# A change to a kernel

A Trainium2 kernel in raw Bass. Each change is traced through the code before it is run; then its result is given, and at the end why.

## The inputs

From the reference program:

~~~python
kernel_name = 'mk_gnn_resnorm_d1_gnn_r8_930787'
_drawn_inputs = setup_inputs
def setup_inputs(seed: int=0):
    np.random.seed(seed)
    _w = jnp.asarray
    def _rec_inputs():
        import jax
        import jax.numpy as jnp
        _gk = jax.random.key(seed)
        x = -0.0003713 + 1 * jax.random.normal(jax.random.fold_in(_gk, 1), (6250, 128), jnp.float32)
        _s = jax.random.randint(jax.random.fold_in(_gk, 2), (100000,), 0, 6250, jnp.int32)
        _d = jax.random.randint(jax.random.fold_in(_gk, 3), (100000,), 0, 6250, jnp.int32)
        _loop = jnp.arange(6250, dtype=jnp.int32)
        src = jnp.concatenate([_s, _d, _loop])
        dst = jnp.concatenate([_d, _s, _loop])
        _o = jnp.argsort(dst, stable=True)
        src = src[_o]
        dst = dst[_o]
        edge_attr_128 = 0.000189758 + 1.00013 * jax.random.normal(jax.random.fold_in(_gk, 11), (206250, 128), jnp.float32)
        return (x, src, dst, edge_attr_128)
    x, src, dst, edge_attr_128 = _rec_inputs()
    def _L0_gnn_setup():
        import jax, jax.numpy as jnp
        import numpy as np
        EPS = 1e-05
        key = jax.random.key(seed)
        ks = jax.random.split(key, 10)
        N, E, D = (12500, 50000, 128)
        H = 2 * D
        x = jax.random.normal(ks[0], (N, D), dtype=jnp.float32)
        edge_index = jax.random.randint(ks[1], (2, E), 0, N, dtype=jnp.int64)
        edge_attr = jax.random.normal(ks[2], (E, D), dtype=jnp.float32)
        s = 1.0 / np.sqrt(D)
        W1 = jax.random.uniform(ks[3], (D, H), jnp.float32, -s, s)
        b1 = jnp.zeros((H,), jnp.float32)
        W2 = jax.random.uniform(ks[4], (H, D), jnp.float32, -1.0 / np.sqrt(H), 1.0 / np.sqrt(H))
        b2 = jnp.zeros((D,), jnp.float32)
        ln_w = jnp.ones((D,), jnp.float32)
        ln_b = jnp.zeros((D,), jnp.float32)
        gn_w = jnp.ones((D,), jnp.float32)
        gn_b = jnp.zeros((D,), jnp.float32)
        gn_ms = jnp.ones((D,), jnp.float32)
        return {'x': x, 'edge_index': edge_index, 'edge_attr': edge_attr, 'W1': W1, 'b1': b1, 'W2': W2, 'b2': b2, 'ln_w': ln_w, 'ln_b': ln_b, 'gn_w': gn_w, 'gn_b': gn_b, 'gn_ms': gn_ms}
    _L0_gnn_all = _L0_gnn_setup()
    _L0_gnn_in = {k: v for k, v in _L0_gnn_all.items() if k in ('W1', 'b1', 'W2', 'b2', 'ln_w', 'ln_b', 'gn_w', 'gn_b', 'gn_ms')}
    del _L0_gnn_all
    return {'x': x, 'src': src, 'dst': dst, 'edge_attr_128': edge_attr_128, 'L0_gnn_W1': _L0_gnn_in['W1'], 'L0_gnn_b1': _L0_gnn_in['b1'], 'L0_gnn_W2': _L0_gnn_in['W2'], 'L0_gnn_b2': _L0_gnn_in['b2'], 'L0_gnn_ln_w': _L0_gnn_in['ln_w'], 'L0_gnn_ln_b': _L0_gnn_in['ln_b'], 'L0_gnn_gn_w': _L0_gnn_in['gn_w'], 'L0_gnn_gn_b': _L0_gnn_in['gn_b'], 'L0_gnn_gn_ms': _L0_gnn_in['gn_ms']}
def setup_inputs(seed=0):
    import zlib
    import numpy as np
    out = dict(_drawn_inputs(seed))
    spreads = {'L0_gnn_b1': (0.0, 0.8),
     'L0_gnn_b2': (0.0, 0.8),
     'L0_gnn_ln_w': (1.0, 0.6),
     'L0_gnn_ln_b': (0.0, 0.8),
     'L0_gnn_gn_w': (1.0, 0.2),
     'L0_gnn_gn_b': (0.0, 0.1),
     'L0_gnn_gn_ms': (1.0, 0.2)}
    factors = {}
    for name, (base, spread) in spreads.items():
        noise = np.random.default_rng([zlib.crc32(name.encode()), seed]).standard_normal(out[name].shape)
        drawn = base * np.exp(spread * noise) if base else spread * noise
        out[name] = jnp.asarray(drawn.astype(out[name].dtype))
    for name, factor in factors.items():
        out[name] = (out[name] * factor).astype(out[name].dtype)
    return out
~~~

## The kernel

This version passes the check below. Parts that the changes do not touch are left out, as marked.

~~~python
from contextlib import ExitStack
import concourse.bass as bass
from concourse import mybir
ALU = mybir.AluOpType
ACT = mybir.ActivationFunctionType
F32 = mybir.dt.float32
F32R = mybir.dt.float32r
BF16 = mybir.dt.bfloat16
I32 = mybir.dt.int32
I16 = mybir.dt.int16
AX_X = mybir.AxisListType.X
P = 128
EPS = 1e-5
SUBS = 4
PER = 6
SUB = P * PER
GROUP = SUBS * SUB
# ... lines 18 to 27 left out
G_WINDOW = 72
G_HALF = G_TILES // 2
PAIR = 2
STRIDE = 16
CHUNK = 250
PAIRS = CHUNK // PAIR
BATCH = 25
BATCHES = PAIRS // BATCH
BP = BATCH + 1
INTER = 2
BLOCKS_B = BP // INTER
MARKED = 3
BANK = 5
BANKS = PAIRS // BANK
# ... lines 42 to 45 left out
DST_SHIFT = 13
# ... lines 47 to 52 left out
KEYS_AT = 12
PARTS = 3
PARTS_AT = (1, 2, 4, 6, 7, 9, 11, 12, 14, 16, 17, 19, 21, 22, 24)
SUMS_AT = ({10: 0, 20: 1}, {5: 2, 15: 3})
# ... lines 57 to 62 stand in the diff
OPS = 4
ACT_TILES = 2
BLOCK = 4
def gnn_kernel(nc, x, src, dst, edge_attr, W1, b1, W2, b2, ln_w, ln_b, gn_w, gn_b, gn_ms, out):
    N, D = x.shape
    E = src.shape[0]
    H = W1.shape[1]
    HC = H // P
    FULL = E // GROUP
    REST = E - FULL * GROUP
    REST_P = REST // PER
    GROUPS = FULL + 1
# ... lines 75 to 77 left out
    CHUNKS = N // CHUNK
    PAIRED = CHUNKS // 2
    EVEN = GROUPS // 32 * 32
    assert D == P and 0 < REST < SUB and REST_P * PER == REST and GROUPS <= 96 and FULL == LEAD + PAIRED * PER_PAIR + GPC + 1
    assert G_REST_E > G_HALF and EVEN < FULL
    assert PARTS == PER // 2 and CHUNKS * CHUNK == N and CHUNKS % 2 == 1 and LEAD == HPC and PIECES[-1][1] == CHUNKS
    PASSES = -(-N // G_WINDOW)
    NT = -(-N // P)
    LAST = N - (NT - 1) * P
    BLOCKS = (NT - 1) // BLOCK
    assert NT % PIECE == 0
    assert BLOCKS * BLOCK == NT - 1 and BLOCKS % 2 == 0
    KEYS = PAIR * NT
    SPAN = 2 * P
    ET = E // SPAN
    SETS = -(-ET // P)
    NPAIR = N // PAIR
    ROWS = E // STRIDE + 1
    LISTED = (ROWS - 1) * STRIDE + P
    assert N <= 1 << DST_SHIFT and 0 < LISTED - E <= P and LISTED % STRIDE == 0 and (ET * SPAN + P) // STRIDE < ROWS and STRIDE == 1 << 4
    listed = nc.dram_tensor("listed", (LISTED,), I32, kind="Internal").ap()
    listed_rows = bass.AP(listed.tensor, 0, [[STRIDE, LISTED // STRIDE], [1, STRIDE]])
    with ExitStack() as ctx:
        def sb(name, shape, dt=F32):
            return ctx.enter_context(nc.sbuf_tensor(name, shape, dt))
        def psum(name, shape, dt=F32):
            return ctx.enter_context(nc.psum_tensor(name, shape, dt))
        def sem(name):
# ... lines 106 to 112 stand in the diff
        KW = KEYS * BP
        pool_m = sb("pool_m", [P, max(2 * NT * D, MARKED * (LW + KW))], BF16)
        mark_lo = [pool_m[:, s * (LW + KW):s * (LW + KW) + LW].rearrange("p (b v r) -> p b v r", v=P, r=INTER)
                   for s in range(MARKED)]
        mark_key = [pool_m[:, s * (LW + KW) + LW:(s + 1) * (LW + KW)].rearrange("p (b v r) -> p b v r", v=KEYS, r=INTER)
                    for s in range(MARKED)]
        x_raw = pool_m[:, 0:2 * NT * D].bitcast(F32)
        xs = x_raw.rearrange("p (t d) -> p t d", d=D)
        behind = pool_m[:, 2 * NT * D:MARKED * (LW + KW)]
        below = behind[:, 0:BELOW * SEARCH * PAIRS].rearrange("p (s v) -> p s v", s=BELOW)
        first_below = behind[:, 0:SETS * PIECES[0][1] * PAIRS].rearrange("p (s v) -> p s v", s=SETS)
        behind_f = behind.bitcast(F32)
        lnstats = behind_f[:, 0:6 * NT].rearrange("p (t s) -> p t s", s=6)
# ... lines 126 to 134 stand in the diff
        rows_f = agg[:, 0:GROUP]
        src_rows = agg[:, GROUP:2 * GROUP].bitcast(I32)
        dst_cols = sb("dst_cols", [P, GROUPS, SUBS * PER], BF16)
        first_of = sb("first_of", [P, SUBS])
        first_gap = sb("first_gap", [P, SUBS])
        place_row = sb("place_row", [P, GROUPS])
# ... lines 141 to 143 left out
        g_edges = edges[:, :, :].rearrange("p s e -> p (s e)")[:, 0:4 * G_HALF * D].rearrange("p (s e) -> p s e", s=4)
        g_onehot = onehot[:, :, :].rearrange("p s e -> p (s e)")[:, 0:2 * G_HALF * G_WINDOW].rearrange(
            "p (s e) -> p s e", s=2)
        hidden = onehot[:, :, :].rearrange("p s e -> p (s e)")[:, 0:2 * HC * CHUNK].rearrange(
            "p (u k n) -> p u k n", u=2, k=HC)
        gelu = behind_f[:, 10 * NT + 6 * CHUNKS:10 * NT + 6 * CHUNKS + 2 * BLOCK * P].rearrange("p (u n) -> p u n", u=2)
        w1 = sb("w1", [P, H])
        w2 = sb("w2", [P, HC, D])
        b1c = sb("b1c", [P, HC])
        par = sb("par", [P, 6])
        B2, LNW, LNB, GNW, GNB, GNM = range(6)
        COVER = 14
        iota_f = sb("iota_f", [P, P])
        prow_i = sb("prow_i", [P, 1], I32)
        prow_f = sb("prow_f", [P, 1])
        pair_i = sb("pair_i", [P, CHUNKS + 2], I32)
        pair_f = sb("pair_f", [P, CHUNKS + 2])
# ... lines 161 to 166 stand in the diff
        row_slot = sb("row_slot", [P, 1], I32)
        first_i = sb("first_i", [P, 1], I32)
# ... lines 169 to 180 stand in the diff
        covered = sb("covered", [P, CHUNKS + 1])
        turned_lo = sb("turned_lo", [P, BATCHES, BP], BF16)
        turned_key = sb("turned_key", [P, BATCHES, BP], BF16)
        ident = sb("ident", [P, P])
# ... lines 185 to 189 left out
        sums = sb("sums", [P, D])
        edge_dst, edge_src = lo_i[:, 0:G_TILES], hi_i[:, 0:G_TILES]
        edge_dst_f = junk[:, 0:G_TILES]
        pass_base = sb("pass_base", [P, 1])
        mv = sb("mv", [P, 2])
        st = sb("st", [P, 24])
        banks = [psum(f"bank{i}", [P, 512]) for i in range(8)]
        cps = banks[0:RING]
        eps = [b[:, 0:D] for b in banks[3:5]]
        turned_sum = [b[:, D:D + SPREAD] for b in banks[3:5]]
        tile_ps, turn_ps, sps = banks[5], banks[6], banks[7]
        KEY0, LO0 = 0, P
        zps = [banks[u][:, :].rearrange("p (k n) -> p k n", k=HC) for u in range(2)]
        hps = [banks[2], banks[3]]
        ops = [banks[4], sps, banks[0], banks[1]]
        TURNS = 4
# ... lines 206 to 211 stand in the diff
        x_loaded = sem("x_loaded")
        x_high = sem("x_high")
        x_split = sem("x_split")
        consts_ready = sem("consts_ready")
        setup = sem("setup")
        base_summed = sem("base_summed")
# ... lines 218 to 220 left out
        pair_row_ready = sem("pair_row_ready")
        below_ready = sem("below_ready")
        below_used = sem("below_used")
        tiles_read = sem("tiles_read")
# ... lines 225 to 241 left out
        pads_ready = sem("pads_ready")
# ... lines 243 to 262 left out
        weights_loaded = sem("weights_loaded")
        params_loaded = sem("params_loaded")
# ... lines 265 to 270 left out
        norm = sem("norm")
# ... lines 272 to 285 left out
        HP = PER // 2 * D
        edge_full = edge_attr[0:FULL * GROUP, :].rearrange("(g s p e) d -> g p s (e d)", s=SUBS, p=P, e=PER)
        edge_rest = edge_attr[FULL * GROUP:E, :].rearrange("(p e) d -> p (e d)", e=PER)
        dst_full = dst[0:FULL * GROUP].rearrange("(g e) -> g e", e=GROUP)
        dst_rest = dst[FULL * GROUP:E].rearrange("(a e) -> a e", a=1)
        src_full = src[0:FULL * GROUP].rearrange("(g e) -> g e", e=GROUP)
        src_rest = src[FULL * GROUP:E].rearrange("(a e) -> a e", a=1)
        G_HD = G_HALF * D
# ... lines 294 to 298 left out
        def column(a):
            return a.rearrange("(p a) -> p a", a=1)
        def load_g_rest(eng, loaded):
            for k in range(2):
                more = min(G_HALF, G_REST_E - k * G_HALF) * D
                eng.dma_start(g_edges[0:G_REST_P, k, :], g_rest[:, k * G_HD:(k + 1) * G_HD]).then_inc(loaded, 16)
                eng.dma_start(g_edges[G_REST_P:G_REST_P + 1, k, 0:more],
                              g_last[:, k * G_HD:k * G_HD + more]).then_inc(loaded, 16)
# ... lines 307 to 316 stand in the diff
                             ).then_inc(edge_loaded[u], 16)
            def load_pair(p, halves):
                for i in range(halves):
                    load(p * PER_PAIR + (LEAD + i // 2), i % 2, SLOT[i],
# ... lines 321 to 323 left out
            with sp.Fori(0, PAIRED) as p:
                load_pair(p, 2 * PER_PAIR)
            load_pair(PAIRED, HPC)
            for k in range(2):
                load(FULL - 1, k, k, 2 * (FULL - 1) + k + 1)
# ... lines 329 to 334 stand in the diff
            def load_group(g, n):
                general(n)
                for k in range(2):
                    sp.dma_start(g_edges[:, k, :], g_full[g, :, k * G_HD:(k + 1) * G_HD]).then_inc(group_loaded, 16)
                for to, a in ((edge_dst, dst), (edge_src, src)):
                    v = a[0:G_FULL * G_GROUP].rearrange("(g p j) -> g p j", p=P, j=G_TILES)
                    sp.dma_start(to[:, :], v[g, :, :]).then_inc(group_loaded, 16)
                for _ in range(4):
                    sp.sem_inc(group_loaded, 16)
            sp.wait_ge(mode_ready, 1)
            with sp.If(sp.value_load(flag_i[0:1, 0:1], min_val=0, max_val=1) > 0):
                with sp.Fori(0, PASSES) as w:
                    with sp.Fori(0, G_FULL) as g:
                        load_group(g, w * G_GROUPS + g)
                    general(w * G_GROUPS + G_FULL)
                    load_g_rest(sp, group_loaded)
                    for to, a in ((edge_dst, dst), (edge_src, src)):
                        whole = a[g_rest0:g_rest0 + G_REST_P * G_TILES].rearrange("(p j) -> p j", j=G_TILES)
                        more = a[g_rest0 + G_REST_P * G_TILES:E].rearrange("(a j) -> a j", a=1)
                        sp.dma_start(to[0:G_REST_P, :], whole).then_inc(group_loaded, 16)
                        sp.dma_start(to[G_REST_P:G_REST_P + 1, 0:G_REST_E], more).then_inc(group_loaded, 16)
            sp.wait_ge(agg_ready, 1)
            sp.dma_start(xs[:, 0:NT - 1, :], x[0:(NT - 1) * P, :].rearrange("(t p) d -> p t d", p=P)
                         ).then_inc(xs_loaded, 16)
            sp.dma_start(xs[0:LAST, NT - 1, :], x[(NT - 1) * P:N, :]).then_inc(xs_loaded, 16)
            out_blocks = out[0:BLOCKS * BLOCK * P, :].rearrange("(k t p) d -> k p t d", p=P, t=2 * BLOCK)
            with sp.Fori(0, BLOCKS // 2) as k:
                sp.wait_ge(out_ready, 2 * (BLOCK - ACT_TILES) * (k + 1))
                sp.wait_ge(act_out_ready, 2 * ACT_TILES * (k + 1))
                sp.dma_start(out_blocks[k, :, :, :], xs[:, bass.ds(k * (2 * BLOCK), 2 * BLOCK), :]
                             ).then_inc(out_stored, 16)
            sp.wait_ge(out_ready, NT - ACT_TILES * BLOCKS)
            sp.dma_start(out[(NT - 1) * P:N, :], xs[0:LAST, NT - 1, :]).then_inc(out_stored, 16)
            sp.wait_ge(out_stored, 16 * (BLOCKS // 2 + 1))
        @block.gpsimd
        def _(pool):
            pool.iota(iota_i[:, :], [[1, P]], base=0, channel_multiplier=0)
            pool.iota(prow_i[:, :], [[0, 1]], base=0, channel_multiplier=1)
            pool.iota(pair_i[:, :], [[PAIR * PAIRS, CHUNKS + 2]], base=0, channel_multiplier=PAIR)
            pool.memset(ones_b[:, :], 1.0)
            pool.memset(ones[:, :], 1.0).then_inc(consts_ready, 1)
            for a, b in PIECES:
                at, to = a * PAIRS, b * PAIRS if b < CHUNKS else NPAIR + 7
                pool.iota(pair_row[:, at:to], [[1, to - at]], base=at, channel_multiplier=0,
                          allow_small_or_imprecise_dtypes=True).then_inc(pair_row_ready, 1)
# ... lines 380 to 382 left out
            def gather_begins(c):
                pool.wait_ge(tile_staged, c + 1)
                pool.sem_inc(gathers_begun, 1)
                pool.indirect_dma_start(begins[0:PAIRS, :], None, listed_rows,
                                        bass.IndirectOffsetOnAxis(tile_slot[0:PAIRS, 0:1], 0)
                                        ).then_inc(begins_loaded, 16)
            def gather_near(c):
                pool.wait_ge(row_staged, c + 1)
                pool.sem_inc(gathers_begun, 1)
# ... lines 392 to 407 stand in the diff
            pool.wait_ge(mode_ready, 1)
            with pool.If(pool.value_load(flag_i[0:1, 0:1], min_val=0, max_val=1) > 0):
                with pool.Fori(0, PASSES * G_GROUPS) as n:
                    pool.wait_ge(group_loaded, (n + 1) * 128)
                    pool.sem_inc(gathers_begun, 1)
                    for j in range(G_TILES):
                        pool.indirect_dma_start(g_edges[:, 2 + j // G_HALF, (j % G_HALF) * D:(j % G_HALF + 1) * D], None, x,
# ... lines 415 to 417 left out
        def _(act):
            act.wait_ge(rows_padded, 1)
            whole = (SETS - 1) * P
            with nc.allow_non_contiguous_dma("a word of each tile"):
                act.dma_start(tile_end_i[:, 0:SETS - 1],
# ... lines 423 to 452 stand in the diff
                nc.scalar.copy(sums[:, :], eps[s]).then_inc(sums_copied, 1)
            def copy_keys(c):
                act.wait_ge(marks_ready, c * BATCHES)
                act.wait_ge(keys_turned, c + 1)
                for at, to in ((LO0, turned_lo), (KEY0, turned_key)):
                    nc.scalar.copy(to[:, :, 0:BATCH], turn_ps[:, at:at + PAIRS].rearrange("p (b n) -> p b n", n=BATCH)
# ... lines 459 to 465 stand in the diff
                                       ).then_inc(keys_ready, 1)
                copy_sums(g, g % GPC)
            def copy_chunk(c, first, at):
                act.wait_ge(chunk_summed, c + 1)
                for k in range(BANKS):
                    act.wait_ge(banks_done, c * BANKS + (k + 1 + CREDIT))
                    nodes = BANK * PAIR
                    nc.scalar.copy(counts[:, :, k * nodes:(k + 1) * nodes].rearrange("p q (i m) -> p q i m", m=PAIR),
                                   cps[k % RING][:, 0:nodes * NT].rearrange("p (i q m) -> p q i m", q=NT, m=PAIR)
                                   ).then_inc(banks_free, 1)
                    if k in at:
                        copy_sums(first + at[k], at[k] % GPC)
# ... lines 478 to 483 left out
            copy_chunk(CHUNKS - 1, FULL - 1 - GPC, SUMS_AT[0])
            copy_sums(FULL - 1, 0)
            copy_sums(FULL, 1)
            act.wait_ge(mode_ready, 1)
            with act.If(act.value_load(flag_i[0:1, 0:1], min_val=0, max_val=1) > 0):
                with act.Fori(0, PASSES * G_GROUPS) as n:
                    act.wait_ge(group_summed, n + 1)
                    nc.scalar.copy(sums[0:G_WINDOW, :], eps[0][0:G_WINDOW, :]).then_inc(group_copied, 1)
            act.wait_ge(weights_loaded, 16 * (2 + HC))
            def relu(u, count):
                act.wait_ge(z_ready, count)
                for c in range(HC):
                    nc.scalar.activation(hidden[:, u, c, :], zps[u][:, c, 0:CHUNK], ACT.Relu,
                                         bias=b1c[:, c:c + 1]).then_inc(hidden_ready, 1)
# ... lines 498 to 501 left out
            for k, (a, b) in enumerate(((st[:, 4:5], turn_ps[:, 1:2]), (st[:, 9:10], st[:, 9:10]))):
                act.wait_ge(root_in, k + 1)
                nc.scalar.activation(a, b, ACT.Sqrt, bias=st[:, 21:22]).then_inc(root_out, 1)
# ... lines 505 to 516 left out
            activate(BLOCKS, 0, BLOCKS - 1, LAST)
# ... lines 518 to 520 left out
            with act.Fori(0, BLOCKS // OPS) as k:
                for u in range(OPS):
                    for t in range(ACT_TILES):
                        at = bass.ds(k * (OPS * BLOCK) + (u * BLOCK + t), 1)
                        yt = xs[:, at, :].rearrange("p a d -> p (a d)")
                        nc.scalar.activation(yt, yt, ACT.Identity, scale=rstd[:, at], bias=lnmean_act[:, at]
                                             ).then_inc(act_out_ready, 1)
        @block.tensor
        def _(pe):
            def search(piece):
                a, b = PIECES[piece]
                for i in range(SETS):
                    n = piece * SETS + i
                    pe.wait_ge(below_ready, n + 1)
                    for c in range(a, b):
                        of = first_below[:, i] if piece == 0 else below[:, n % BELOW]
                        last = nc.tensor.matmul(tile_ps[0:PAIRS, c:c + 1], of[:, (c - a) * PAIRS:(c - a + 1) * PAIRS],
                                                ones_b[:, :], start=(n == 0 and c == 0), stop=(i == SETS - 1),
# ... lines 539 to 544 stand in the diff
                             ident[0:GROUPS, 0:GROUPS], start=True, stop=True, skip_group_check=True)
            nc.tensor.matmul(sps[0:1, P:P + GROUPS], first_of[0:GROUPS, 0:1], ident[0:GROUPS, 0:GROUPS],
                             start=False, stop=True, skip_group_check=True).then_inc(base_summed, 1)
            rows = rows_f.rearrange("g (s p e) -> g s p e", s=SUBS, e=PER)
            for t in range(SUBS * PER):
                k, s, j = t // HALF, t % HALF // (PER // 2), t % (PER // 2)
                last = nc.tensor.transpose(banks[t // PER][:, t % PER * GROUPS:(t % PER + 1) * GROUPS],
                                           rows[0:GROUPS, s, :, k * (PER // 2) + j], ident[0:GROUPS, 0:GROUPS])
                if t % PER == PER - 1:
                    last.then_inc(turned, 1)
            def sum_half(u, s, k, subs=SUBS, part=None):
                oh = onehot[:, u % PLACES, :].rearrange("p (j w) -> p j w", w=WINDOW)
                for j in range(PER // 2) if part is None else (part,):
                    for b in range(subs):
                        t = b * (PER // 2) + j
                        last = nc.tensor.matmul(eps[s][b * WINDOW:(b + 1) * WINDOW, :], oh[:, t, :],
                                                edges[:, u, t * D:(t + 1) * D], start=(k == 0 and j == 0),
# ... lines 562 to 580 left out
                        if k == 0 and g > 0:
                            turn_sums(g - 1, (g - 1) % GPC)
            def turn_keys(c):
                pe.wait_ge(keys_made, c + 1)
# ... lines 585 to 594 stand in the diff
            def count_chunk(c, p, odd, halves, keys=True):
                first = p * PER_PAIR + LEAD
                for k in range(BANKS):
                    b = k // BPB
# ... lines 599 to 602 left out
                    for i in range(BANK):
                        n = (k % BPB) * BANK + i
                        last = nc.tensor.matmul(cps[k % RING][:, i * KEYS:(i + 1) * KEYS],
                                                mark_lo[b % MARKED][:, n // INTER, :, n % INTER],
                                                mark_key[b % MARKED][:, n // INTER, :, n % INTER],
# ... lines 608 to 633 left out
            pe.wait_ge(x_split, NT // PIECE)
# ... lines 635 to 639 left out
            pe.wait_ge(keys_ready, 2 * CHUNKS)
# ... lines 641 to 666 left out
            pe.wait_ge(weights_loaded, 16 * (2 + HC))
# ... lines 668 to 693 left out
            for k in range(2):
                pe.wait_ge(mean_in, k + 1)
                nc.tensor.matmul(turn_ps[:, k:k + 1], ones[:, :], st[:, k:k + 1],
# ... lines 697 to 712 left out
            nc.tensor.transpose(ops[0][0:LAST, 0:P], gelu[:, 0, 0:LAST], ident[:, :]).then_inc(out_turned, 1)
        @block.vector
        def _(dve):
            steps = [0]
            def link(ins, chain, count):
                count[0] += 1
                ins.then_inc(chain, 1)
# ... lines 720 to 726 stand in the diff
            link(dve.memset(x_raw[96:P, (NT - 1) * D:NT * D], 0.0), setup, steps)
            dve.engine_nop().then_inc(rows_padded, 1)
            dve.wait_ge(consts_ready, 1)
            dve.tensor_copy(iota_f[:, :], iota_i[:, :])
            dve.tensor_copy(pair_f[:, :], pair_i[:, :])
            dve.tensor_copy(prow_f[:, :], prow_i[:, :])
            link(dve.tensor_scalar(slot_i[:, :], prow_i[:, :], WINDOW - 1, None, ALU.bitwise_and), setup, steps)
            dve.tensor_copy(slot_f[:, :], slot_i[:, :])
            dve.tensor_scalar(pair_w[:, :], pair_f[:, :], float(1 << DST_SHIFT), None, ALU.mult)
            dve.tensor_scalar(ident[:, :], iota_f[:, :], prow_f[:, 0:1], None, ALU.is_equal
# ... lines 737 to 754 stand in the diff
                dve.tensor_copy(tile_slot[0:PAIRS, :], tile_rows[0:PAIRS, bass.ds(c, 1)]).then_inc(tile_staged, 1)
            dve.memset(tile_f[:, :], 0.0)
            link(dve.memset(tile_rows[:, :], 0), setup, steps)
            search(0)
            dve.wait_ge(below_used, SETS)
            read_tiles(*PIECES[0])
            dve.engine_nop().then_inc(tiles_read, 1)
# ... lines 762 to 769 stand in the diff
                                   AX_X, ALU.min), setup, steps)
            link(dve.tensor_scalar(first_gap[0:GROUPS, :], first_of[0:GROUPS, :], first_of[0:GROUPS, 0:1], None,
                                   ALU.subtract), setup, steps)
            for s in range(SUBS):
                part = rows_f[0:GROUPS, s * SUB:(s + 1) * SUB]
                dve.tensor_scalar(part, part, first_of[0:GROUPS, s:s + 1], None, ALU.subtract).then_inc(setup, 1)
            steps[0] += SUBS
            link(dve.tensor_copy(first_wide[0:GROUPS, :, :], first_gap[0:GROUPS, :].rearrange("g (s a) -> g s a", a=1)
                                 .to_broadcast([GROUPS, SUBS, WINDOW])), setup, steps)
            dve.engine_nop().then_inc(rows_ready, 1)
            dve.wait_ge(base_summed, 1)
            dve.tensor_copy(base_i[:, 0:GROUPS], sps[0:1, P:P + GROUPS])
            link(dve.tensor_scalar(place_row[:, :], sps[:, 0:GROUPS], slot_f[:, 0:1], None, ALU.add), setup, steps)
            for q in range(TURNS):
                dve.wait_ge(turned, q + 1)
                dve.tensor_copy(dst_cols[:, :, q * PER:(q + 1) * PER],
                                banks[q][:, 0:PER * GROUPS].rearrange("p (t g) -> p g t", g=GROUPS)).then_inc(setup, 1)
            steps[0] += TURNS
            dve.wait_ge(setup, steps[0])
# ... lines 789 to 805 left out
            def base_of(g):
                return dve.value_load(base_i[0:1, bass.ds(g, 1)], min_val=0, max_val=N - 1)
            def add(g, s, base, chunks=None):
                dve.wait_ge(sums_turned, g + 4)
                dve.wait_ge(edges_added, g + 2)
                if chunks is not None:
                    dve.wait_ge(chunk_added, chunks)
# ... lines 813 to 818 stand in the diff
            dve.memset(turned_lo[:, :, :], -1.0)
            link(dve.memset(turned_key[:, :, :], -1.0), setup, steps)
            dve.engine_nop().then_inc(pads_ready, 1)
            def prep_chain(ins, count):
# ... lines 823 to 825 left out
            def stage_row(c):
                dve.wait_ge(begins_loaded, c * 16 + 16)
                n = c * STEPS
                prep_chain(dve.tensor_scalar(junk[0:PAIRS, :], begins[0:PAIRS, :], pair_w[0:PAIRS, bass.ds(c, 1)], 0.0,
                                             ALU.is_lt, ALU.add, accum_out=first_f[0:PAIRS, :]), n + 1)
                prep_chain(dve.scalar_tensor_tensor(first_i[0:PAIRS, :], tile_f[0:PAIRS, bass.ds(c, 1)], float(SPAN),
                                                    first_f[0:PAIRS, :], ALU.mult, ALU.add), n + 2)
                dve.tensor_scalar(row_slot[0:PAIRS, :], first_i[0:PAIRS, :], 4, None, ALU.arith_shift_right
                                  ).then_inc(row_staged, 1)
            def make_keys(c, before=True):
# ... lines 836 to 839 left out
                w = near[0:PAIRS, :]
                dve.tensor_scalar(lo_i[0:PAIRS, :], w, P - 1, None, ALU.bitwise_and).then_inc(prep, 1)
# ... lines 842 to 846 left out
                dve.scalar_tensor_tensor(junk[0:PAIRS, 0:P], node_f[0:PAIRS, :], -1.0, node_f[0:PAIRS, :],
                                         ALU.add, ALU.mult).then_inc(prep, 1)
                dve.tensor_copy(lo_f[0:PAIRS, :], lo_i[0:PAIRS, :]).then_inc(prep, 1)
# ... lines 850 to 853 left out
                dve.tensor_scalar(junk[0:PAIRS, 0:P], junk[0:PAIRS, 0:P], 0.0, 0.0, ALU.is_equal, ALU.add,
                                  accum_out=covered[0:PAIRS, bass.ds(c, 1)]).then_inc(keys_made, 1)
                dve.wait_ge(keys_made, c + 1)
            def mark_batch(c, b):
# ... lines 858 to 863 left out
                for rows, to, n in ((turned_lo, mark_lo, P), (turned_key, mark_key, KEYS)):
                    of = rows[:, b:b + 1, :].rearrange("p a (b r) -> p (a b) r", r=INTER).rearrange(
                        "p b (a r) -> p b a r", a=1)
                    last = dve.tensor_tensor(to[b % MARKED], values[:, :, 0:n, :].to_broadcast([P, BLOCKS_B, n, INTER]),
                                             of.to_broadcast([P, BLOCKS_B, n, INTER]), ALU.is_equal)
                last.then_inc(marks_ready, 1)
            def add_chunk(c, groups):
                dve.wait_ge(chunk_summed, c + 2)
                dve.wait_ge(edges_added, groups + 2)
                at = agg[:, bass.ds(c * CHUNK, CHUNK)]
                dve.tensor_tensor(at, at, sps[:, 0:CHUNK], ALU.add).then_inc(chunk_added, 1)
            for g in range(GPC):
                mark_lead(g, 0)
# ... lines 877 to 884 stand in the diff
            for g in range(GPC, LEAD):
                mark_lead(g, 0)
                add(g - GPC, g % GPC, base_of(g - GPC))
# ... lines 888 to 897 stand in the diff
            stage_row(1)
            mark_pair(0, 0)
            add(LEAD - 2, 0, base_of(LEAD - 2))
            add(LEAD - 1, 1, base_of(LEAD - 1))
# ... lines 902 to 908 left out
            def even(c, p, last=False):
# ... lines 910 to 918 left out
                add(first, 0, base0, c + 1)
# ... lines 920 to 932 left out
            def odd(c, p):
# ... lines 934 to 944 left out
                add(first + 3, 1, base3, c + 1)
# ... lines 946 to 948 left out
                add(first + 4, 0, base4, c + 1)
# ... lines 950 to 957 left out
            even(CHUNKS - 1, PAIRED, last=True)
            steps = [0]
            def step(ins):
                link(ins, norm, steps)
            dve.memset(st[:, 21:22], EPS)
            step(dve.memset(st[:, COVER:COVER + TURNS + 2], 0.0))
            dve.tensor_reduce(st[0:PAIRS, COVER:COVER + 1], covered[0:PAIRS, :], AX_X, ALU.add)
            dve.tensor_scalar(first_wide[0:GROUPS, :, 0], first_gap[0:GROUPS, :], float(SPREAD - WINDOW), None, ALU.is_gt)
            step(dve.tensor_scalar(first_wide[0:GROUPS, :, 1], first_gap[0:GROUPS, :], float(PAD // 2), None, ALU.is_lt))
            step(dve.tensor_tensor(first_wide[0:GROUPS, :, 0], first_wide[0:GROUPS, :, 0], first_wide[0:GROUPS, :, 1],
                                   ALU.mult))
            step(dve.scalar_tensor_tensor(first_wide[0:GROUPS, :, 0], first_gap[0:GROUPS, :], 0.0,
                                          first_wide[0:GROUPS, :, 0], ALU.is_lt, ALU.add))
            dve.tensor_reduce(st[0:GROUPS, COVER + 1:COVER + 2], first_wide[0:GROUPS, :, 0], AX_X, ALU.add)
            marked = GROUPS * SUBS * PER // TURNS
            every = dst_cols[:, :, :].rearrange("p g t -> p (g t)")
            for q in range(TURNS):
                step(dve.tensor_scalar(junk[:, :].bitcast(BF16)[:, 0:marked], every[:, q * marked:(q + 1) * marked],
                                       float(WINDOW), 0.0, ALU.is_lt, ALU.add,
                                       accum_out=st[:, COVER + 2 + q:COVER + 3 + q]))
            dve.engine_nop().then_inc(cover_in, 1)
            for k in range(2):
                mark_lead(FULL - 1, k)
            put(FULL - 1, 0)
            add(FULL - GPC, FULL % GPC, base_of(FULL - GPC), CHUNKS)
            for k in range(2):
                mark_lead(FULL, k)
            put(FULL, 1)
            dve.wait_ge(cover_summed, 1)
            step(dve.tensor_reduce(wide[:, 0:1], turn_ps[:, 2:2 + TURNS], AX_X, ALU.add))
            dve.tensor_scalar(wide[:, 1:2], turn_ps[:, 0:1], float(E), None, ALU.not_equal)
            step(dve.tensor_scalar(wide[:, 0:1], wide[:, 0:1], float(E + (SUBS - 1) * SUB), None,
                                   ALU.not_equal))
            step(dve.tensor_tensor(wide[:, 0:1], wide[:, 0:1], wide[:, 1:2], ALU.max))
            step(dve.tensor_scalar(wide[:, 1:2], turn_ps[:, 1:2], 0.0, None, ALU.not_equal))
            step(dve.tensor_tensor(wide[:, 0:1], wide[:, 0:1], wide[:, 1:2], ALU.max))
            step(dve.tensor_copy(flag_i[:, :], wide[0:1, 0:1]))
            dve.engine_nop().then_inc(mode_ready, 1)
            flag = dve.value_load(flag_i[0:1, 0:1], min_val=0, max_val=1)
            add_chunk(CHUNKS - 1, FULL - 1)
            dve.wait_ge(chunk_added, CHUNKS + 1)
            for g in range(FULL - 1, GROUPS):
                add(g, g % GPC, base_of(g))
            dve.wait_ge(edges_added, GROUPS + 2)
            with dve.If(flag > 0):
# ... lines 1003 to 1005 left out
                with dve.Fori(0, PASSES) as w:
# ... lines 1007 to 1010 left out
                    with dve.Fori(0, G_GROUPS) as g:
# ... lines 1012 to 1024 left out
                        at = agg[:, bass.ds(w * G_WINDOW, G_WINDOW)]
                        dve.tensor_tensor(at, at, turned_sum[0][:, 0:G_WINDOW], ALU.add).then_inc(group_added, 1)
                        dve.wait_ge(group_added, n + 1)
            dve.engine_nop().then_inc(agg_ready, 1)
            dve.wait_ge(params_loaded, 16 * 6)
            def keep(c, u, count):
                hc = h[:, bass.ds(c * CHUNK, CHUNK)]
                dve.wait_ge(h_summed, count)
                dve.tensor_scalar(hc, hps[u][:, 0:CHUNK], par[:, B2:B2 + 1], None, ALU.add).then_inc(h_ready, 1)
# ... lines 1034 to 1039 left out
            dve.wait_ge(h_stats, CHUNKS)
# ... lines 1041 to 1044 left out
            dve.tensor_scalar(c(0), m, 1.0 / D, None, ALU.mult).then_inc(mean_in, 1)
# ... lines 1046 to 1049 left out
            dve.tensor_scalar(c(1), c(3), 1.0 / D, None, ALU.mult).then_inc(mean_in, 1)
# ... lines 1051 to 1058 left out
            dve.scalar_tensor_tensor(c(9), v, c(9), c(8), ALU.mult, ALU.add).then_inc(root_in, 1)
# ... lines 1060 to 1067 left out
            dve.engine_nop().then_inc(affine_ready, 1)
            dve.wait_ge(xs_loaded, 32)
            def finish(t0, u, count, tiles, rows):
# ... lines 1071 to 1073 left out
                dve.scalar_tensor_tensor(y, y, 2.0, got, ALU.mult, ALU.add).then_inc(y_ready, 1)
# ... lines 1075 to 1080 left out
            dve.memset(lnstats[:, NT - 1, :], 1.0).then_inc(ln, 1)
# ... lines 1082 to 1090 left out
            dve.wait_ge(ln_stats, NT)
            steps = [1]
# ... lines 1093 to 1102 left out
            dve.tensor_tensor(rstd[:, :], rstd[:, :], lngap[:, :], ALU.add).then_inc(root_in, 1)
            dve.wait_ge(root_out, 3)
            lnstep(dve.reciprocal(rstd[:, :], rstd[:, :]))
            def normalise(t, rows):
                yt = xs[0:rows, bass.ds(t, 1), :].rearrange("p a d -> p (a d)")
                dve.tensor_scalar(yt, yt, lnmean[0:rows, bass.ds(t, 1)], rstd[0:rows, bass.ds(t, 1)],
                                  ALU.subtract, ALU.mult).then_inc(out_ready, 1)
            lnstep(dve.scalar_tensor_tensor(lnmean_act[:, :], lnmean[:, :], -1.0, rstd[:, :], ALU.mult, ALU.mult))
            dve.engine_nop().then_inc(scales_ready, 1)
# ... lines 1112 to 1137 left out
~~~

## The check

Each version is built for the chip and then run in the instruction-level simulator with its race detector on. The run must end, and the outputs must be finite and agree with the reference within bounds. A version can fail by a data race, a semaphore race, a deadlock, NaN or inf, wrong values, a read of memory that it has not written, or a refusal by the build. The simulator fills memory that was never written with NaN and refuses most reads of bytes that still belong to an earlier tile. The race detector takes semaphore waits and drains, with what follows from them, as order. Queue order serves between TensorE's matmuls and transposes, except in the row-tile case below; on another engine it does not order a compute instruction's write after an earlier compute instruction's read, whatever the distance. It also counts as data races, when nothing orders them, two engines on one PSUM bank and 32-partition quadrant, reads included; two matmuls from different row tiles of one tiling mode into one bank and quadrant; and two Pool instructions in which different Q7 cores both read or both write the same 16 partitions, the cores being counted from each operand's start partition. A wait on an engine's compute instruction covers its earlier compute instructions. Most reads of SBUF or PSUM bytes last written under another tensor's name are refused, padding included.

## Change 1, to the kernel above

~~~diff
--- before.py
+++ after.py
@@ -57,6 +57,7 @@
 TURNS_AT = ({14: 0, 24: 1}, {9: 2, 19: 3})
 LAST_TURN_Q = 10
 PIECES = ((0, 4), (4, 14), (14, 25))
+EARLY = 4
 BELOW = 3
 SEARCH = 11
 PIECE = 7
@@ -106,7 +107,9 @@
             return ctx.enter_context(nc.semaphore(name))
         edges = sb("edges", [P, HALVES, HALF * D])
         onehot = sb("onehot", [P, PLACES, HALF * WINDOW])
+        counts_at = -(-nc.sbuf_base // 32) * 32
         counts = sb("counts", [P, NT, CHUNK], F32R)
+        pair_row = nc.alloc_sbuf_tensor_at("pair_row", [P, NPAIR + 7], I16, offset=counts_at)
         x_hi = sb("x_hi", [P, NT, D], F32R)
         x_lo = sb("x_lo", [P, NT, D], F32R)
         LW = P * BP
@@ -126,9 +129,8 @@
         lnmean, lngap, rstd = [behind_f[:, k * NT:(k + 1) * NT] for k in (6, 7, 8)]
         lnmean_act = behind_f[:, 9 * NT:10 * NT]
         stats = behind_f[:, 10 * NT:10 * NT + 6 * CHUNKS].rearrange("p (c s) -> p c s", s=6)
-        listing = sb("listing", [P, NPAIR + 7], BF16)
-        pair_row = listing[:, :].bitcast(I16)
-        values = listing[:, 0:P * INTER].rearrange("p (a v r) -> p a v r", a=1, r=INTER)
+        value_row = sb("value_row", [P, P * INTER], BF16)
+        values = value_row[:, :].rearrange("p (a v r) -> p a v r", a=1, r=INTER)
         agg = sb("agg", [P, N + SPREAD])
         h = agg[:, 0:N]
         rows_i = agg[:, 0:GROUP].bitcast(I32)
@@ -161,6 +163,7 @@
         pair_w = sb("pair_w", [P, CHUNKS + 2])
         tile_end_i = sb("tile_end_i", [P, SETS], I32)
         tile_end = sb("tile_end", [P, SETS])
+        tile_bias = sb("tile_bias", [P, SETS])
         tile_f = sb("tile_f", [P, CHUNKS + 2])
         tile_rows = sb("tile_rows", [P, CHUNKS + 2], I32)
         tile_slot = sb("tile_slot", [P, 1], I32)
@@ -169,12 +172,12 @@
         first_f = sb("first_f", [P, 1])
         begins = sb("begins", [P, SPAN], I32)
         near = begins[:, 0:P]
-        first_wide = begins[:, P:2 * P].bitcast(F32).rearrange("p (s w) -> p s w", s=SUBS)
         iota_i = begins[:, 0:P]
         junk = sb("junk", [P, SPAN])
         lo_i = sb("lo_i", [P, P], I32)
         hi_i = sb("hi_i", [P, P], I32)
         node_i = junk[:, P:2 * P].bitcast(I32)
+        first_wide = junk[:, P:2 * P].rearrange("p (s w) -> p s w", s=SUBS)
         no_edges = lo_i[0:1, :]
         lo_f = sb("lo_f", [P, P])
         node_f = sb("node_f", [P, P])
@@ -206,6 +209,7 @@
         rows_padded = sem("rows_padded")
         dst_loaded = sem("dst_loaded")
         ends_loaded = sem("ends_loaded")
+        ends_ready = sem("ends_ready")
         src_loaded = sem("src_loaded")
         listed_ready = sem("listed_ready")
         listed_stored = sem("listed_stored")
@@ -307,10 +311,15 @@
         block = ctx.enter_context(nc.Block())
         @block.sync
         def _(sp):
+            sp.dma_start(rows_i[0:EVEN, :], dst_full[0:EVEN, :]).then_inc(dst_loaded, 16)
             sp.wait_ge(rows_padded, 2)
-            sp.dma_start(rows_i[0:EVEN, :], dst_full[0:EVEN, :]).then_inc(dst_loaded, 16)
             sp.dma_start(rows_i[EVEN:FULL, :], dst_full[EVEN:FULL, :]).then_inc(dst_loaded, 16)
             sp.dma_start(rows_i[FULL:GROUPS, 0:REST], dst_rest).then_inc(dst_loaded, 16)
+            sp.wait_ge(src_loaded, 48)
+            sp.wait_ge(rows_padded, 3)
+            sp.dma_start(x_raw[:, 0:(NT - 1) * D].rearrange("p (t d) -> p t d", d=D),
+                         x[0:(NT - 1) * P, :].rearrange("(t p) d -> p t d", p=P)).then_inc(x_loaded, 16)
+            sp.dma_start(x_raw[0:LAST, (NT - 1) * D:NT * D], x[(NT - 1) * P:N, :]).then_inc(x_loaded, 16)
             def load(g, k, u, free):
                 sp.wait_ge(halves_free, free)
                 sp.dma_start(edges[:, u, :].rearrange("p (s e) -> p s e", s=SUBS), edge_full[g, :, :, k * HP:(k + 1) * HP]
@@ -329,6 +338,12 @@
             sp.wait_ge(halves_free, 2 * FULL + 2)
             for k in range(2):
                 sp.dma_start(edges[0:REST_P, 2 + k, 0:HP], edge_rest[:, k * HP:(k + 1) * HP]).then_inc(tail_loaded, 16)
+            for k, a in enumerate((b2, ln_w, ln_b, gn_w, gn_b, gn_ms)):
+                sp.dma_start(par[:, k:k + 1], column(a)).then_inc(params_loaded, 16)
+            sp.dma_start(w1[:, :], W1).then_inc(weights_loaded, 16)
+            sp.dma_start(w2[:, :, :], W2.rearrange("(c p) d -> p c d", p=P)).then_inc(weights_loaded, 16)
+            for c in range(HC):
+                sp.dma_start(b1c[:, c:c + 1], column(b1[c * P:(c + 1) * P])).then_inc(weights_loaded, 16)
             def general(n):
                 sp.wait_ge(slots_clear, n + 1)
                 sp.sem_inc(passes_begun, 1)
@@ -392,16 +407,14 @@
                 pool.indirect_dma_start(near[0:PAIRS, :], None, listed_rows,
                                         bass.IndirectOffsetOnAxis(row_slot[0:PAIRS, 0:1], 0)
                                         ).then_inc(near_loaded, 16)
+            pool.iota(value_row[:, :], [[1, P], [0, INTER]], base=0, channel_multiplier=0,
+                      allow_small_or_imprecise_dtypes=True).then_inc(pads_ready, 1)
             pool.wait_ge(listed_stored, 64)
             pool.wait_ge(consts_ready, 2)
-            pool.wait_ge(base_summed, 1)
             gather_begins(0)
+            gather_near(0)
             pool.wait_ge(turned, TURNS)
             pool.memset(agg[:, :], 0.0).then_inc(agg_zeroed, 1)
-            pool.wait_ge(below_ready, SETS * len(PIECES))
-            pool.iota(listing[:, 0:P * INTER], [[1, P], [0, INTER]], base=0, channel_multiplier=0,
-                      allow_small_or_imprecise_dtypes=True).then_inc(pads_ready, 1)
-            gather_near(0)
             with pool.Fori(1, CHUNKS + 2) as c:
                 gather_begins(c)
                 gather_near(c)
@@ -423,30 +436,35 @@
                               dst_tiles[0:whole, SPAN - 1].rearrange("(s p) -> p s", p=P)).then_inc(ends_loaded, 16)
                 act.dma_start(tile_end_i[0:ET - whole, SETS - 1:SETS],
                               dst_tiles[whole:ET, SPAN - 1:SPAN]).then_inc(ends_loaded, 16)
-            act.wait_ge(rows_padded, 2)
             act.dma_start(src_rows[0:EVEN, :], src_full[0:EVEN, :]).then_inc(src_loaded, 16)
             act.dma_start(src_rows[EVEN:FULL, :], src_full[EVEN:FULL, :]).then_inc(src_loaded, 16)
             act.dma_start(src_rows[FULL:GROUPS, 0:REST], src_rest).then_inc(src_loaded, 16)
             act.wait_ge(rows_padded, 3)
-            act.dma_start(x_raw[:, 0:(NT - 1) * D].rearrange("p (t d) -> p t d", d=D),
-                          x[0:(NT - 1) * P, :].rearrange("(t p) d -> p t d", p=P)).then_inc(x_loaded, 16)
-            act.dma_start(x_raw[0:LAST, (NT - 1) * D:NT * D], x[(NT - 1) * P:N, :]).then_inc(x_loaded, 16)
             act.dma_start(listed[E:LISTED].rearrange("(a e) -> a e", a=1), no_edges[:, 0:LISTED - E]
                           ).then_inc(listed_stored, 16)
+            def search(piece, sets):
+                a, b = PIECES[piece]
+                act.wait_ge(ends_ready, 1)
+                act.wait_ge(pair_row_ready, piece + 1)
+                for i in sets:
+                    n = piece * SETS + i
+                    act.wait_ge(below_used, max(SETS, n + 1 - BELOW))
+                    nc.scalar.activation(below[:, n % BELOW, 0:(b - a) * PAIRS], pair_row[:, a * PAIRS:b * PAIRS],
+                                         ACT.Sign, bias=tile_bias[:, i:i + 1]).then_inc(below_ready, 1)
+            search(1, range(EARLY))
             act.wait_ge(listed_ready, 1)
             listed_full = listed[0:FULL * GROUP].rearrange("(g e) -> g e", e=GROUP)
             act.dma_start(listed_full[0:EVEN, :], src_rows[0:EVEN, :]).then_inc(listed_stored, 16)
             act.dma_start(listed_full[EVEN:FULL, :], src_rows[EVEN:FULL, :]).then_inc(listed_stored, 16)
             act.dma_start(listed[FULL * GROUP:E].rearrange("(a e) -> a e", a=1), src_rows[FULL:GROUPS, 0:REST]
                           ).then_inc(listed_stored, 16)
-            for k, a in enumerate((b2, ln_w, ln_b, gn_w, gn_b, gn_ms)):
-                act.dma_start(par[:, k:k + 1], column(a)).then_inc(params_loaded, 16)
-            act.dma_start(w1[:, :], W1).then_inc(weights_loaded, 16)
-            act.dma_start(w2[:, :, :], W2.rearrange("(c p) d -> p c d", p=P)).then_inc(weights_loaded, 16)
-            for c in range(HC):
-                act.dma_start(b1c[:, c:c + 1], column(b1[c * P:(c + 1) * P])).then_inc(weights_loaded, 16)
+            search(1, range(EARLY, SETS))
             act.wait_ge(x_loaded, 32)
-            nc.scalar.copy(x_hi[:, :, :], x_raw.rearrange("p (t d) -> p t d", d=D)).then_inc(x_high, 1)
+            for i in range(NT // PIECE):
+                at = slice(i * PIECE, (i + 1) * PIECE)
+                nc.scalar.copy(x_hi[:, at, :], x_raw[:, i * PIECE * D:(i + 1) * PIECE * D].rearrange("p (t d) -> p t d", d=D)
+                               ).then_inc(x_high, 1)
+            search(2, range(SETS))
             def copy_sums(g, s):
                 act.wait_ge(halves_free, g * 2 + (2 + HALVES))
                 act.wait_ge(sums_turned, g + 3)
@@ -459,7 +477,7 @@
                                    ).then_inc(keys_ready, 1)
             for g in range(LEAD):
                 if g == GPC:
-                    act.wait_ge(pads_ready, 1)
+                    act.wait_ge(pads_ready, 2)
                     act.wait_ge(keys_turned, 1)
                     for at, to in ((LO0, turned_lo), (KEY0, turned_key)):
                         nc.scalar.copy(to[:, :, 0:BATCH], turn_ps[:, at:at + PAIRS].rearrange("p (b n) -> p b n", n=BATCH)
@@ -539,6 +557,8 @@
                                                 skip_group_check=True)
                     last.then_inc(below_used, 1)
             search(0)
+            pe.wait_ge(tiles_read, 1)
+            search(1)
             pe.wait_ge(consts_ready, 2)
             pe.wait_ge(rows_ready, 1)
             nc.tensor.matmul(sps[:, 0:GROUPS], first_wide[0:GROUPS, :, :].rearrange("g s w -> g (s w)"),
@@ -585,10 +605,8 @@
                 for at, rows in ((LO0, lo_f), (KEY0, node_f)):
                     last = nc.tensor.transpose(turn_ps[:, at:at + PAIRS], rows[0:PAIRS, :], ident[0:PAIRS, 0:PAIRS])
                 last.then_inc(keys_turned, 1)
+            search(2)
             lead_groups(0)
-            pe.wait_ge(tiles_read, 1)
-            for piece in range(1, len(PIECES)):
-                search(piece)
             turn_keys(0)
             lead_groups(GPC)
             turn_sums(LEAD - 1, (LEAD - 1) % GPC)
@@ -720,7 +738,6 @@
                 dve.wait_ge(chain, count[0])
             link(dve.memset(tile_end_i[:, :], 2 * N), setup, steps)
             dve.engine_nop().then_inc(rows_padded, 1)
-            dve.memset(src_rows[EVEN:96, REST:GROUP], 0)
             link(dve.memset(rows_i[EVEN:96, REST:GROUP], PAD), setup, steps)
             dve.engine_nop().then_inc(rows_padded, 1)
             dve.memset(no_edges[:, :], NO_EDGE)
@@ -737,18 +754,20 @@
                               ).then_inc(consts_ready, 1)
             dve.wait_ge(ends_loaded, 32)
             link(dve.tensor_scalar(tile_end[:, :], tile_end_i[:, :], 1.0 / PAIR, None, ALU.mult), setup, steps)
+            link(dve.tensor_scalar(tile_bias[:, :], tile_end[:, :], -1.0, -0.25, ALU.mult, ALU.add), setup, steps)
+            dve.engine_nop().then_inc(ends_ready, 1)
             def search(piece):
                 a, b = PIECES[piece]
                 dve.wait_ge(pair_row_ready, piece + 1)
                 for i in range(SETS):
-                    n = piece * SETS + i
-                    if piece:
-                        dve.wait_ge(below_used, max(SETS, n + 1 - BELOW))
-                    to = first_below[:, i] if piece == 0 else below[:, n % BELOW]
-                    dve.tensor_scalar(to[:, 0:(b - a) * PAIRS], pair_row[:, a * PAIRS:b * PAIRS],
+                    dve.tensor_scalar(first_below[:, i], pair_row[:, a * PAIRS:b * PAIRS],
                                       tile_end[:, i:i + 1], None, ALU.is_gt).then_inc(below_ready, 1)
-            def read_tiles(a, b):
-                link(dve.tensor_copy(tile_f[0:PAIRS, a:b], tile_ps[0:PAIRS, a:b]), setup, steps)
+            def read_tiles(a, b, signs=False):
+                if signs:
+                    link(dve.tensor_scalar(tile_f[0:PAIRS, a:b], tile_ps[0:PAIRS, a:b], 0.5, 0.5 * P * SETS,
+                                           ALU.mult, ALU.add), setup, steps)
+                else:
+                    link(dve.tensor_copy(tile_f[0:PAIRS, a:b], tile_ps[0:PAIRS, a:b]), setup, steps)
                 link(dve.tensor_scalar(tile_rows[0:PAIRS, a:b], tile_f[0:PAIRS, a:b], float(SPAN // STRIDE), None, ALU.mult),
                      setup, steps)
             def stage_tile(c):
@@ -762,8 +781,11 @@
             stage_tile(0)
             dve.wait_ge(dst_loaded, 48)
             dve.wait_ge(src_loaded, 48)
-            link(dve.scalar_tensor_tensor(src_rows[0:GROUPS, :], rows_i[0:GROUPS, :], DST_SHIFT, src_rows[0:GROUPS, :],
-                                          ALU.logical_shift_left, ALU.bitwise_or), setup, steps)
+            for rows, at in ((GROUPS, slice(0, REST)), (FULL, slice(REST, GROUP))):
+                dve.scalar_tensor_tensor(src_rows[0:rows, at], rows_i[0:rows, at], DST_SHIFT, src_rows[0:rows, at],
+                                         ALU.logical_shift_left, ALU.bitwise_or).then_inc(setup, 1)
+            steps[0] += 2
+            dve.wait_ge(setup, steps[0])
             dve.engine_nop().then_inc(listed_ready, 1)
             link(dve.tensor_copy(rows_f[0:GROUPS, :], rows_i[0:GROUPS, :]), setup, steps)
             link(dve.tensor_reduce(first_of[0:GROUPS, :], rows_f[0:GROUPS, :].rearrange("g (s e) -> g s e", s=SUBS),
@@ -813,6 +835,7 @@
                 at = agg[:, bass.ds(base, SPREAD)]
                 dve.tensor_tensor(at, at, turned_sum[s], ALU.add).then_inc(edges_added, 1)
             def split_x(i):
+                dve.wait_ge(x_high, i + 1)
                 at = bass.ds(i * PIECE, PIECE)
                 dve.tensor_tensor(x_lo[:, at, :], xs[:, at, :], x_hi[:, at, :].bitcast(F32), ALU.subtract
                                   ).then_inc(x_split, 1)
@@ -877,8 +900,8 @@
                 mark_lead(g, 1)
                 put(g, g)
             stage_row(0)
-            for piece in range(1, len(PIECES)):
-                search(piece)
+            for i in range(NT // PIECE):
+                split_x(i)
             make_keys(0, False)
             stage_tile(1)
             dve.wait_ge(agg_zeroed, 1)
@@ -888,10 +911,7 @@
                 mark_lead(g, 1)
                 put(g, g % GPC)
             dve.wait_ge(below_used, len(PIECES) * SETS)
-            read_tiles(PIECES[1][0], CHUNKS)
-            dve.wait_ge(x_high, 1)
-            for i in range(NT // PIECE):
-                split_x(i)
+            read_tiles(PIECES[1][0], CHUNKS, signs=True)
             dve.wait_ge(x_split, NT // PIECE)
             dve.wait_ge(pads_ready, 2)
             mark_batch(0, 0)
~~~

### Trace

1. The hunks in order.
 - `EARLY = 4`.
 - `pair_row` becomes an I16 tensor placed over `counts`.
 - `listing` gives way to `value_row`.
 - `tile_bias` and `ends_ready` are new.
 - `first_wide` moves from `begins[:, P:2 * P]` to `junk[:, P:2 * P]`.
 - SP issues the first dst load without a wait, and takes over the x loads and later the weight and parameter loads.
 - Pool writes `value_row` early, drops `base_summed` and `below_ready`, and moves `gather_near(0)` up.
 - ACT runs searches 1 and 2 with Sign and copies `x_hi` in pieces. Its `pads_ready` wait becomes 2.
 - PE moves its searches.
 - DVE drops the src padding, adds the bias, splits the OR in two and moves `split_x`.

2. Sizes: E = 206250 and GROUP = 3072, so FULL = 67, REST = 426, GROUPS = 68, EVEN = 64. NT = 49, LAST = 106, ET = 805, SETS = 7, PAIRS = 125.

3. Does `pair_row` lie inside `counts`? It takes 3132·2 = 6264 B and `counts` takes 49·250·4 = 49000 B. It is written and read only under its own name. `counts` is first written in `copy_chunk`, after `banks_done`. That follows DVE's marks, which follow `dve.wait_ge(below_used, len(PIECES) * SETS)`, hence every ACT and DVE read of `pair_row`. The order holds. The space balance falls: 6264 B leave and 512 B arrive.

4. Does the early dst load meet the padding? The load covers partitions 0..63, the memset 64..95. They are disjoint, and the two later loads still wait for `rows_padded` 2. Without the `src_rows` memset, row 67 beyond column 426 is unwritten. The OR now covers `(GROUPS, 0:REST)` and `(FULL, REST:GROUP)`, so it avoids those bytes. The stores also take row 67 only to REST.

5. The x loads on SP: partitions 96..105 of the last tile are memset by DVE first, then `rows_padded` 3 is signalled after a linked wait. `sp.wait_ge(rows_padded, 3)` orders the WAW. `first_below` and `below` sit in `behind`, past `x_raw`.

6. Weights and parameters: SP issues them before `general`. The consumers still wait `weights_loaded` 16·(2+HC) and `params_loaded` 96, and the same number of DMAs increments each. The totals agree.

7. Is the Sign arithmetic right? `tile_end` is a multiple of 0.5 and the bias is −end − 0.25. A pair above the end gives at least +0.25, an equal one −0.25, so zero never occurs. The sum S over 896 signs gives (S + 896)/2, which is `0.5` and `0.5 * P * SETS`. ±1 is exact in bf16. Values match the old is_gt count.

8. `below_ready` has two incrementers. DVE gives 7; ACT waits `below_used` at least 7 before its first, so PE has passed all DVE increments. For n = 7 ACT waits 7; for n = 10 it waits 8, which frees slot 10 % 3 = 1 last held by n = 7; for n = 20 it waits 18, which frees n = 17. The DVE read of `tile_ps` for piece 0 precedes `tiles_read`, on which PE waits before `search(1)`. The second read waits for 21. No PSUM overlap is left.

9. Is there a cycle? ACT does four sets, then waits `listed_ready`, which DVE gives before it waits `base_summed`. PE `search(1)` needs ACT sets 4..6, available after that. PE `search(2)` needs ACT after `x_loaded`, which needs only SP. Pool's `gather_near(0)` needs DVE `stage_row(0)`, which needs `begins_loaded`, given by Pool just before. DVE waits for `agg_zeroed` only after `make_keys(0, False)`. No cycle appears in the printed lines.

10. `pads_ready`: Pool adds one and DVE one. Both readers wait for 2, the total, so no ambiguous wait remains. `split_x(i)` waits `x_high` i+1, and the mark tiles wait for `x_split` 7.

11. Pool without `base_summed`: the gather overwrites `begins[0:125, 0:256]`. `first_wide` is no longer there, and the `iota_i` copy is covered by `consts_ready` 2. That dropped wait is harmless.

12. Does `first_wide` in `junk` meet other uses? Early on, PE reads it in the matmul just before the one that increments `base_summed`; DVE waits `base_summed` 1 before `stage_row(0)` rewrites `junk`. That use closes.

13. The late use is the coverage check. After linked steps comes `dve.tensor_reduce(st[0:GROUPS, COVER + 1:COVER + 2], first_wide[0:GROUPS, :, 0], AX_X, ALU.add)`, with no increment and no wait. The next engine instruction is `step(dve.tensor_scalar(junk[:, :].bitcast(BF16)[:, 0:marked], ...))` for q = 0. Here marked = 68·24/4 = 408 bf16, bytes 0..815 of `junk`. `first_wide` occupies bytes 512..1023, and its column 0 for s = 0, 1, 2, 3 is at bytes 512, 640, 768 and 896. The first three, on partitions 0..67, are overwritten.

14. Could anything order that read before the write? The assignments to `marked` and `every` emit nothing, and no line is left out between. `step` waits only after its own instruction. The previous `step` waits before the reduce. On DVE, queue order does not order a write after an earlier read under the check. In the old layout the reduce read `begins` and the write went to `junk`, so no pair existed. The Trainium skill's page on VectorE ("VectorE: DVE Perf Modes") describes a DRAIN between ops but calls it a start-to-start gap rather than a visibility fence.

15. The pair runs once, outside any branch, on every schedule. Values would probably still be right, since the write starts behind the short read. No earlier certain fault was found; the placed allocation's acceptance by the builder is the remaining uncertainty. The forecast is a data race between the `first_wide` reduce and the q = 0 scratch write to `junk`.

Verdict before the run: it fails with a data race (chance of passing: 7 in 100).

### Result

The version failed with a data race.

~~~text
RaceCondition: Single-core race (core 0)
WRITE(junk) without proper synchronization with prior op READ(junk) which is DVE instruction #946, but this WRITE is only synchronized with DVE instructions through #945.
Prior Instruction I-3689 : DVE TensorReduce wait:S[norm]>=4 out=[dt.float32@st_set+15:[[24, 68], [1, 1]]] in=[dt.float32@junk_set+128:[[256, 68], [32, 4]]] op=AluOpType.add axis=AxisListType.X 
Current Instruction I-3690 : DVE TensorScalarPtr out=[dt.bfloat16@junk_set:[[512, 128], [1, 408]], dt.float32@st_set+16:[[24, 128], [1, 1]]] in=[dt.bfloat16@dst_cols_set:[[1632, 128], [1, 408]], 32, 0] op0=AluOpType.is_lt reverse0=False op1=AluOpType.add reverse1=False apply_transpose=False is_tensor_scalar_addr=False is_scalar_tensor_tensor=False is_tensor_tensor_scan=False negate_second_output=False  update:S[norm]++1
~~~

## Trying a fix

Step 13 found it: instruction #946, the `tensor_reduce` of `first_wide`, reads `junk` from float 128 (byte 512), and the q = 0 write covers bytes 0 to 815. The coverage ends at #945. The repair tried here makes DVE wait for that reduce before the write; `step` supplies this.

~~~diff
--- before.py
+++ after.py
@@ -989,5 +989,5 @@
             step(dve.scalar_tensor_tensor(first_wide[0:GROUPS, :, 0], first_gap[0:GROUPS, :], 0.0,
                                           first_wide[0:GROUPS, :, 0], ALU.is_lt, ALU.add))
-            dve.tensor_reduce(st[0:GROUPS, COVER + 1:COVER + 2], first_wide[0:GROUPS, :, 0], AX_X, ALU.add)
+            step(dve.tensor_reduce(st[0:GROUPS, COVER + 1:COVER + 2], first_wide[0:GROUPS, :, 0], AX_X, ALU.add))
             marked = GROUPS * SUBS * PER // TURNS
             every = dst_cols[:, :, :].rearrange("p g t -> p (g t)")
~~~

The reduce now increments `norm`, and DVE waits for that count before it writes `junk` for q = 0, so the read is complete. The later `step` waits take their counts from `steps` and rise with it. A left-out line that waits for `norm` by a fixed number would be the risk, or a second race behind the first. The printed tail has neither, so a pass is likely. Chance of passing: 88 in 100.

The patched version passed the check.

The pass confirms the diagnosis and that no second fault lay behind it under the check; the patched version was not run on a chip. The patch adds one increment of `norm` and one wait, which order exactly the reported pair, and it keeps all of change 1. The pass also shows that no left-out line is broken by the extra `norm` count, the risk that the forecast named.

## Why change 1 failed

The deciding rule comes from the stated check: DVE queue order does not order a write after an earlier read. The bare reduce and the q = 0 write stand in the passing kernel too, where different tensors, `begins` and `junk`, protected them.

Harm on a chip is not settled, since no run shown was on one. The Trainium skill's page "VectorE: DVE Perf Modes" measures stale values where a read follows a write with no wait, and says that a next op that is not held starts earlier.

The trace in hindsight. The forecast of the trace was right, and steps 13 and 14 decided it.

Step 3 is incomplete in "512 B arrive": `tile_bias` adds 7·4 = 28 B per partition before padding. The balance still falls.

Step 9 is false in "`x_loaded`, which needs only SP". SP first waits for `src_loaded` 48, which ACT's three loads give, and for `rows_padded` 3, which DVE gives. ACT issues those loads before its first search, so no cycle follows.

Step 15's "Values would probably still be right" is a guess that no run tested. The first run already settles its doubt about the placed allocation of `pair_row`: the build accepted it, since a version is built before the race detector runs on it. The early moves in steps 3 to 12 draw no objection from the check.

To carry over. When a view is moved onto another scratch tensor, list every access to the view and every access to the new host that overlaps it, where at least one of the two writes, in code the diff leaves alone too. Check that a wait or a drain, or what follows from them, orders each pair. The order of the VectorE queue alone does not order a write after an earlier read under the check.
